# A change to a kernel

A Trainium2 kernel in raw Bass. Each change is traced through the code before it is run; then its result is given, and at the end why.

## The inputs

The reference program's inputs, by name, type and shape:

~~~text
x: float32 [16, 128, 256]
ctx_1024: float32 [16, 128, 256]
g_xattn: float32 [1]
g_ffn: float32 [1]
L0_xattn_ln_g: float32 [256]
L0_xattn_ln_b: float32 [256]
L0_xattn_cln_g: float32 [256]
L0_xattn_cln_b: float32 [256]
L0_xattn_Wq: float32 [256, 1024]
L0_xattn_Wkv: float32 [256, 128]
L0_xattn_Wo: float32 [1024, 256]
L0_xattn_Wff1: float32 [256, 2048]
L0_xattn_Wff2: float32 [1024, 256]
L0_ffn_gate_w: float32 [8, 256]
L0_ffn_up_w: float32 [8, 256, 256]
L0_ffn_up_b: float32 [8, 256]
L0_ffn_down_w: float32 [8, 256, 256]
L0_ffn_down_b: float32 [8, 256]
L0_ffn_sh_up_w: float32 [256, 256]
L0_ffn_sh_up_b: float32 [256]
L0_ffn_sh_down_w: float32 [256, 256]
L0_ffn_sh_down_b: float32 [256]
~~~

## The kernel

This version passes the check below. Parts that the changes do not touch are left out, as marked.

~~~python
from contextlib import ExitStack
import numpy as np
import concourse.bass as bass
from concourse import mybir
F32 = mybir.dt.float32
F32R = mybir.dt.float32r
I32 = mybir.dt.int32
ALU = mybir.AluOpType
ACT = mybir.ActivationFunctionType
AX = mybir.AxisListType
P = 128
NB, D = 16, 256
# ... lines 13 to 15 left out
KT = D // P
# ... lines 17 to 54 left out
ST = 4 * P
TPS = ST // P
# ... lines 57 to 76 left out
def program(nc, x, ctx_in, g_xattn, g_ffn, ln_g, ln_b, cln_g, cln_b, Wq, Wkv, Wo, Wff1, Wff2,
            gate_w, up_w, up_b, down_w, down_b, sh_up_w, sh_up_b, sh_down_w, sh_down_b, out):
    stack = ExitStack()
    with stack:
        def sb(name, shape, dt=F32):
            return stack.enter_context(nc.sbuf_tensor(name, shape, dt))
        def sem(name):
            return stack.enter_context(nc.semaphore(name))
# ... lines 85 to 96 left out
        ones, before = gate_t[:, 4 * NE:4 * NE + P], gate_t[:, 4 * NE + P:4 * NE + 2 * P]
# ... lines 98 to 137 left out
        spare = sb("spare", [P, 4 * ROW + 8])
# ... lines 139 to 208 left out
        hh = q_t.rearrange("p a m n -> p (a m n)").rearrange("p (s a m n) -> p s a m n", s=2, a=2, m=KT)
        hf = norm_probs.rearrange("p s (m n) -> p s m n", m=KT)
# ... lines 211 to 263 left out
        pv_filled = sem("pv_filled")
        oh_done = sem("oh_done")
        o_ready = sem("o_ready")
        wo_done = sem("wo_done")
        tanh_done = sem("tanh_done")
        u1_done = sem("u1_done")
        uh_done = sem("uh_done")
        u_ready = sem("u_ready")
        ff2_done = sem("ff2_done")
        x1_done = sem("x1_done")
        xmh_done = sem("xmh_done")
        lgt_done = sem("lgt_done")
        lt_filled = sem("lt_filled")
        route_step = sem("route_step")
        gap_done = sem("gap_done")
        gexp_done = sem("gexp_done")
        chosen_done = sem("chosen_done")
        ranks_filled = sem("ranks_filled")
        slots_done = sem("slots_done")
        token_done = sem("token_done")
        row_copied = sem("row_copied")
        send_steps = sem("send_steps")
        routed = sem("routed")
        starts_done = sem("starts_done")
        pad_done = sem("pad_done")
        pads_stored = sem("pads_stored")
        table_step = sem("table_step")
        bias_stored = sem("bias_stored")
        bias_in = sem("bias_in")
        tile_biased = sem("tile_biased")
        down_biased = sem("down_biased")
        tables_done = sem("tables_done")
        shares_done = sem("shares_done")
        turns_done = sem("turns_done")
        gathered = [sem(f"gathered{i}") for i in range(4)]
        gT_filled = sem("gT_filled")
        xgh_done = sem("xgh_done")
        xg_ready = sem("xg_ready")
        meta_ready = sem("meta_ready")
        tile_up_filled = sem("tile_up_filled")
        tile_silu_done = sem("tile_silu_done")
        hT_filled = sem("hT_filled")
        hTh_done = sem("hTh_done")
        hT_ready = sem("hT_ready")
        tile_down_filled = sem("tile_down_filled")
        y_copied = sem("y_copied")
        y_added = [sem(f"y_added{i}") for i in range(4)]
        up_filled = sem("up_filled")
# ... lines 312 to 318 stand in the diff
        written = sem("written")
        stored = sem("stored")
        block = stack.enter_context(nc.Block())
        def buffer(n):
            if n < NCA:
                i = n % NSTAGE
                return (stage[:, i, :] if i < 2 else spare[:, 0:1024] if i == 2 else slow_stage), i
            i = (3, 0, 1)[n - NCA]
            return (stage[:, i, :] if i < 2 else slow_stage), i
        park_src = stage[:, 0, :].rearrange("p (k n) -> p k n", k=4)
        park_parts = [stage[:, 1 - i, :].bitcast(F32R).rearrange("p (k n) -> p k n", k=4) for i in range(2)]
        def tile_loop(step):
            for t in range(-2, TILES + 3):
                step(t, t % 4)
        def runs(t):
            return 0 <= t < TILES
        def chunk_split(n):
            c, (src, _) = CHUNKS_A[n], buffer(n)
            i = int(c[-1])
            if c.startswith("wq"):
                return src, wq[0][:, i, :], wq[1][:, i, :]
            if c.startswith("ff1"):
                w = [t.rearrange("p k (h n) -> p (k h) n", h=2)[:, :, 256 * i:256 * i + 256] for t in wf1]
                return src.rearrange("p (k n) -> p k n", k=4), w[0], w[1]
            w = [t[:, 4 * i:4 * i + 4, :] for t in (wf2 if c.startswith("ff2") else wo)]
            return src.rearrange("p (k n) -> p k n", k=4), w[0], w[1]
        def expert_split(c):
            dst = shared if c == 0 else experts[:, (c - 1) * 2048:c * 2048].rearrange("p (m k n) -> p m k n", m=4, k=KT)
            return buffer(NCA + c)[0].rearrange("p (m k n) -> p m k n", m=2, k=KT), dst
        def chunk_loads(n):
            s, _ = buffer(n)
            if n >= NCA:
                c = n - NCA
                s = s.rearrange("p (m k n) -> p m k n", m=2, k=KT)
                pair = (sh_up_w, sh_down_w) if c == 0 else (up_w[c - 1], down_w[c - 1])
                return [(s[:, m], w.rearrange("(k p) n -> p k n", p=P)) for m, w in enumerate(pair)]
            name = CHUNKS_A[n]
            if name == "wkv":
                return [(s[:, 0:KT * P].rearrange("p (k n) -> p k n", k=KT), Wkv.rearrange("(k p) n -> p k n", p=P))]
            i = int(name[-1])
            if name.startswith("wq"):
                return [(s, Wq[i * P:(i + 1) * P, :])]
            if name.startswith("ff1"):
                src = Wff1.rearrange("(k p) (h n) -> p k h n", p=P, h=2)[:, :, :, 256 * i:256 * i + 256]
                dst = s.rearrange("p (k h n) -> p k h n", k=KT, h=2)
                return [(dst[:, k], src[:, k]) for k in range(KT)]
            w = Wff2 if name.startswith("ff2") else Wo
            return [(s.rearrange("p (k n) -> p k n", k=4), w.rearrange("(k p) n -> p k n", p=P)[:, 4 * i:4 * i + 4, :])]
# ... lines 367 to 375 left out
        def tiles_of(rows, j):
            return rows[2 + TPS * j:2 + TPS * j + TPS].rearrange("b p d -> p b d")
# ... lines 378 to 380 left out
        def _(sp):
            def load_x(g):
                sp.dma_start(xs[:, 2 * g:2 * g + 2, :], x[2 * g:2 * g + 2].rearrange("b p d -> p b d")
                             ).then_inc(x_in[g], 16)
            def load_ctx(g):
                if g > 0:
                    sp.wait_ge(cnorm_done, g)
                sp.dma_start(ct[:, :, :], ctx_in[2 * g:2 * g + 2].rearrange("b p d -> p b d")
                             ).then_inc(ctx_loaded, 16)
            def load_chunk(n):
                buf = buffer(n)[1]
                before = [m for m in range(n) if buffer(m)[1] == buf]
                if before:
                    split(sp, before[-1])
                for dst, src in chunk_loads(n):
                    sp.dma_start(dst, src).then_inc(stage_full[buf], 16)
# ... lines 397 to 405 left out
            sp.dma_start(bias_copy[0], up_b).then_inc(bias_stored, 16)
            load_ctx(2)
            load_chunk(NCA)
            split(sp, 8)
            split(sp, 9)
            for g in range(1, NG - 1):
                if g > 1:
                    sp.wait_ge(park_stored, 32 * (g - 1))
                e = PARK_FROM + g - 1
                for m, w in enumerate((up_w[e], down_w[e])):
                    sp.dma_start(park_src[:, KT * m:KT * m + KT, :], w.rearrange("(k p) n -> p k n", p=P)
                                 ).then_inc(stage_full[0], 16)
                if g + 2 < NG:
                    load_ctx(g + 2)
                sp.wait_ge(park_lo, 4 * g)
                for i, part in enumerate(park_parts):
                    sp.dma_start(parked[e - PARK_FROM, :, i::2, :],
                                 part.bitcast(F32).rearrange("p (m k) n -> p m (k n)", m=2)).then_inc(park_stored, 16)
            sp.wait_ge(park_stored, 32 * (NG - 2))
            for c in (1, 2):
                load_chunk(NCA + c)
            sp.wait_ge(pad_done, 3)
            sp.wait_ge(starts_done, 1)
            for e in range(NE):
                first = sp.value_load(start_at[0:1, e:e + 1], min_val=0, max_val=PAD_ROW - AHEAD)
                sp.dma_start(slot_rows[bass.ds(first, AHEAD)].rearrange("(a p) n -> p a n", p=P),
                             pad_row.unsqueeze(1).broadcast_to((P, AHEAD // P, ROW))).then_inc(pads_stored, 16)
            pads = slot_rows[PAD_ROW:IDLE_ROW].rearrange("(a p) n -> p a n", p=P)
            sp.dma_start(pads[:, :, 0:D], pad_row[:, 0:D].unsqueeze(1).broadcast_to((P, NPAD, D))).then_inc(pads_stored, 16)
            for k in range(NPAD):
                sp.dma_start(pads[:, k, D:ROW], pad_pairs[k % 3].rearrange("p e k -> p (e k)")).then_inc(pads_stored, 16)
            def load_parked(e):
                sp.dma_start(experts[:, e * 2048:(e + 1) * 2048].bitcast(F32),
                             parked[e - PARK_FROM].rearrange("p m n -> p (m n)")).then_inc(weights_in, 16)
            sp.wait_ge(mix_filled, mix_index(f"FF{NU - 1}", NG - 1, False, True) + 1)
            for e in range(PARK_FROM, 5):
                load_parked(e)
            sp.wait_ge(ff2_done, NG * NU)
            load_parked(5)
            load_parked(6)
            sp.wait_ge(wo_done, NG * NU)
            sp.wait_ge(bias_stored, 16)
            sp.wait_ge(down_sums_stored, 16)
            for i, v in enumerate((up_bias, down_bias)):
                sp.dma_start(v, bias_copy[i:i + 1].rearrange("o e d -> o (e d)").broadcast_to((P, NE * D))
                             ).then_inc(bias_in, 16)
            load_parked(7)
            def tile_unit(t):
                return sp.value_load(tile_row[t:t + 1, 0:1], min_val=0, max_val=IDLE_ROW // P - 1)
            def load_tile(t):
                unit = units.pop(t)
                sp.dma_start(rows_g[:, t % 4, :], by_tile[bass.ds(unit, 1)].rearrange("a p n -> p (a n)")
                             ).then_inc(gathered[t % 4], 16)
            by_tile = slot_rows.rearrange("(a p) n -> a p n", p=P)
            sp.wait_ge(dn_freed, USE_DOWN[0] + 2)
            sp.dma_start(tiles_of(out, 0), xs[:, 0:TPS, :]).then_inc(written, 16)
            sp.wait_ge(tables_done, 1)
            units = {t: tile_unit(t) for t in range(4)}
            sp.wait_ge(routed, 64 * (NG + 1))
            for t in range(TILES):
# ... lines 466 to 471 stand in the diff
        def _(pool):
            pool.memset(ident[:, :], 0.0).then_inc(ident_done, 1)
            pool.wait_ge(ident_done, 1)
            pool.affine_select(out=ident[:, :], in_=ident[:, :], compare_op=ALU.not_equal, fill=1.0, base=0,
                               pattern=[[-1, P]], channel_multiplier=1).then_inc(ident_done, 1)
            pool.dma_start(shared_rows, sh_down_b.rearrange("(a n) -> a n", a=1).broadcast_to((NE, D))
                           ).then_inc(down_rows_in, 16)
            pool.dma_start(down_rows, down_b).then_inc(down_rows_in, 16)
            pool.memset(ones.bitcast(F32), 1.0)
            pool.memset(chosen.bitcast(F32), 0.0)
            pool.iota(iota_e, [[1, NE]], base=0, channel_multiplier=0, allow_small_or_imprecise_dtypes=True)
            pool.iota(taken, [[REGION, NE]], base=0, channel_multiplier=0, allow_small_or_imprecise_dtypes=True)
            pool.iota(slot, [[P, 4]], base=IDLE_ROW, channel_multiplier=1)
            pool.iota(token_step, [[0, 2]], base=GT, channel_multiplier=0)
            pool.memset(before.bitcast(F32), 1.0).then_inc(sort_consts, 1)
            pool.wait_ge(sort_consts, 1)
            pool.affine_select(out=before, in_=before.bitcast(F32), compare_op=ALU.is_gt, fill=0.0,
                               base=0, pattern=[[1, P]], channel_multiplier=-1).then_inc(sort_consts, 1)
            def split_lo(n):
                src, hi, lo = chunk_split(n)
                pool.wait_ge(chunk_hi_done, n)
                for i in range(4):
                    src_i, hi_i, lo_i = [t[:, i] if len(t.shape) == 3 else t[:, 256 * i:256 * i + 256] for t in (src, hi, lo)]
                    done = pool.tensor_tensor(lo_i, src_i, hi_i.bitcast(F32), ALU.subtract)
                done.then_inc(chunk_split_done[n], 1)
            def transposed_lo(dst, count, ready):
                pool.wait_ge(tfh_done, count)
                pool.tensor_tensor(dst[1][:, :, :], tf[:, :, :], dst[0][:, :, :].bitcast(F32), ALU.subtract
                                   ).then_inc(ready, 1)
            def expert_lo(c):
                src, dst = expert_split(c)
                pool.wait_ge(ring_hi_done, c + 1)
                for m in range(2):
                    for k in range(KT):
                        done = pool.tensor_tensor(dst[:, 2 * m + 1, k], src[:, m, k], dst[:, 2 * m, k].bitcast(F32),
                                                  ALU.subtract)
                done.then_inc(ring_ready, 1)
            def send(rows, k):
                pool.indirect_dma_start(slot_rows[:, :], bass.IndirectOffsetOnAxis(ap=slot[:, k:k + 1], axis=0),
                                        rows[:, k // 2, :], None).then_inc(routed, 16)
            def iteration(g, first=False, last=False):
                for s in range(NU):
                    u = g * NU + s
                    pool.wait_ge(rden_done, u + 1)
                    pool.tensor_tensor(pr[:, s % 2], pr[:, s % 2],
                                       rden[:, s % 2, :].unsqueeze(2).broadcast_to((P, 4, P)),
                                       ALU.mult).then_inc(probs_ready, 1)
                    pool.wait_ge(uh_done, u + 1)
                    pool.tensor_tensor(uT[1][:, s % 2, :], uf[:, :], uT[0][:, s % 2, :].bitcast(F32),
                                       ALU.subtract).then_inc(u_ready, 1)
# ... lines 522 to 534 left out
                    if s in PARK_STEPS and not first and not last:
                        k = PARK_STEPS.index(s)
                        pool.wait_ge(park_hi, g * 4 + (k - 3))
                        pool.tensor_tensor(park_parts[1][:, k], park_src[:, k], park_parts[0][:, k].bitcast(F32),
                                           ALU.subtract).then_inc(park_lo, 1)
# ... lines 540 to 546 left out
                        pool.iota(pad_row[:, D:ROW].rearrange("p (e k) -> p e k", k=2)[:, :, 0].bitcast(I32), [[0, NE]],
                                  base=0, channel_multiplier=1)
                        for i, first_token in enumerate((P, NTOK + GT, NTOK + GT + P)):
                            pool.iota(pad_pairs[i][:, :, 0].bitcast(I32), [[0, NE]], base=first_token, channel_multiplier=1)
                        pool.memset(upto.rearrange("p e f -> p (e f)"), 1.0)
                        pool.iota(this_tile, [[0, 1]], base=0, channel_multiplier=1, allow_small_or_imprecise_dtypes=True)
                        pool.iota(tile_before, [[0, 1]], base=-1, channel_multiplier=1, allow_small_or_imprecise_dtypes=True)
                        pool.iota(window_tiles, [[1, WIN_TILES]], base=0, channel_multiplier=WINDOW,
                                  allow_small_or_imprecise_dtypes=True)
                        pool.iota(tokens_last, [[P, 2], [0, NE]], base=NTOK, channel_multiplier=1).then_inc(pad_done, 1)
                        pool.wait_ge(pad_done, 2)
                        pool.affine_select(out=upto, in_=upto, compare_op=ALU.is_ge, fill=0.0,
                                           base=0, pattern=[[1, NE], [-1, NE]], channel_multiplier=0).then_inc(pad_done, 1)
                    if s == 4 and last:
                        pool.wait_ge(pad_done, 3)
                        for i in range(4):
                            r = slice(32 * i, 32 * i + 32)
                            pool.dma_start(out[0, r, :], pad_row[r, 0:D]).then_inc(y_added[i], 16)
                    if s in (4, 5) and last:
                        expert_lo(s - 4)
                    if first:
                        for n in CHUNK_SLOT.get(s, []):
                            split_lo(n)
                if not last:
                    transposed_lo(xnT, g * 2 + 4, xnT_ready)
                if first:
                    pool.memset(xrow[:, :, D:ROW], 0.0).then_inc(token_done, 1)
                    pool.wait_ge(token_done, 1)
                    pool.iota(tokens, [[P, 2], [0, NE]], base=0, channel_multiplier=1).then_inc(token_done, 1)
            split_lo(2)
            pool.wait_ge(down_sums_done, 1)
            pool.dma_start(bias_copy[1], down_rows).then_inc(down_sums_stored, 16)
            split_lo(4)
            split_lo(5)
            iteration(0, first=True)
            with pool.Fori(1, NG - 1) as g:
                iteration(g)
            iteration(NG - 1, last=True)
            expert_lo(2)
            pool.wait_ge(pads_stored, 16 * (NE + 1 + NPAD))
            pool.wait_ge(slots_done, NG)
            pool.wait_ge(row_copied, NG)
            pool.wait_ge(token_done, NG + 1)
            for k in range(4):
                send(xrow, k)
            pool.wait_ge(slots_done, NG + 1)
            for k in range(4):
                send(xrow_last, k)
# ... lines 595 to 605 stand in the diff
            pool.wait_ge(stored, 16 * (TPS - 1))
            for t in range(TILES):
                if t == 1:
                    pool.wait_ge(turns_done, 1)
                if t >= 1:
                    due_1, due_2 = [pool.value_load(turns[t:t + 1, i:i + 1], min_val=0, max_val=16) for i in range(2)]
                if t >= 3:
                    pool.wait_ge(y_added[(t - 3) % 4], 16 * ((t - 3) // 4) + 32)
                if t >= 2:
                    pool.wait_ge(y_added[(t - 2) % 4], due_2 + (16 * ((t - 2) // 4) + 16))
                if t >= 1:
                    pool.wait_ge(y_added[(t - 1) % 4], due_1 + (16 * ((t - 1) // 4) + 16))
                else:
                    for i in range(4):
                        pool.wait_ge(y_added[i], 16)
                pool.wait_ge(y_copied, t + 1)
                pool.sem_inc(send_steps, 1)
                at = (t % RING) * D
                pool.indirect_dma_start(out_rows, bass.IndirectOffsetOnAxis(ap=meta[:, t, 0:1].bitcast(I32), axis=0),
                                        ys[:, at:at + D], None, compute_op=ALU.add).then_inc(y_added[t % 4], 16)
            for i in range(4):
                pool.wait_ge(y_added[i], 16 * len(range(i, TILES, 4)) + 16)
        @block.scalar
        def _(act):
            for i, v in enumerate((ln_g, ln_b, cln_g, cln_b, sh_up_b)):
                act.dma_start(rows[i:i + 1, :], v.rearrange("(a n) -> a n", a=1)).then_inc(rows_in, 16)
            act.dma_start(rows[5:NROW, :], gate_w).then_inc(rows_in, 16)
            for i, v in enumerate((g_xattn, g_ffn)):
                act.dma_start(gates_in[:, i:i + 1], v.rearrange("(a n) -> a n", a=1).broadcast_to((P, 1))
                              ).then_inc(gates_loaded, 16)
            def transposed_hi(name, g, first, last, dst):
                act.wait_ge(mix_freed, mix_index(name, g, first, last) + 1)
                act.activation(dst[:, :, :], tf[:, :, :], ACT.Copy).then_inc(tfh_done, 1)
            def keys_hi(g, first, last):
                b = mix_ps[mix_bank("K", g, first, last)]
                act.wait_ge(mix_filled, mix_index("K", g, first, last) + 1)
                if g is not None:
                    act.wait_ge(u1_done, g * NU + NU)
                act.activation(kvT[:, :], b[:, 0:GT], ACT.Copy).then_inc(kvT_done, 1)
                for a in range(2):
                    done = act.activation(kz[0][DH * a:DH * a + DH, :, a, :],
                                          b[0:DH, 0:GT].rearrange("p (b n) -> p b n", b=2), ACT.Copy, scale=DH ** -0.5)
                done.then_inc(kh_done, 1)
            def values_hi(g, first, last):
                b = mix_ps[mix_bank("V", g, first, last)]
                act.wait_ge(mix_filled, mix_index("V", g, first, last) + 1)
                if g is not None:
                    act.wait_ge(pv_filled, g * NU + NU)
# ... lines 654 to 762 left out
            def hidden_hi(step):
                def activate(m):
                    act.wait_ge(up_filled, step * KT + m + 1)
                    if step >= 2:
                        act.wait_ge(h_ready, (step - 2) * KT + m + 1)
                    act.activation(hf[:, step % 2, m, :], up_ps[2 * (step % 2) + m][:, :], ACT.Silu, bias=cols[:, m, 4:5]
                                   ).then_inc(silu_done, 1)
                def high_part(m):
                    act.wait_ge(silu_done, step * KT + m + 1)
                    if m == 0 and step >= 2:
                        act.wait_ge(dn_filled, USE_DOWN[step - 2] + 1)
                    act.activation(hh[:, step % 2, 0, m, :], hf[:, step % 2, m, :], ACT.Copy).then_inc(hh_done, 1)
                if step == TPS - 1:
# ... lines 776 to 790 left out
            def tile_step(t, c):
                if runs(t + 2):
                    act.wait_ge(gT_filled, t + 3)
                    act.activation(xg[0][:, c % 2], halves(bank[c % 2], 4)[:, 0:2, :], ACT.Copy).then_inc(xgh_done, 1)
                if runs(t - 1):
# ... lines 796 to 798 left out
                if runs(t - 3):
# ... lines 800 to 805 left out
                if runs(t):
# ... lines 807 to 810 left out
        def _(dve):
            def norm_step(call, k, lo, hi, g_ctx, g_x, g_x1, after):
# ... lines 813 to 827 left out
                elif k == 3:
                    dve.tensor_tensor(mean[:, c], bn[:, c, 1], bn[:, c, 4], ALU.add)
                    dve.tensor_tensor(rt[:, c], bn[:, c, 1], bn[:, c, 4], ALU.subtract)
# ... lines 831 to 850 left out
            def norm_apply(call, tiles, dst, col, done):
                dve.wait_ge(ln_step, ln_base(call) + LN_STEPS)
                for i, t in enumerate(tiles):
                    last = dve.tensor_scalar(dst[:, i, :], t, mean[:, col + i:col + i + 1], ry[:, col + i:col + i + 1],
                                             ALU.subtract, ALU.mult)
# ... lines 856 to 875 left out
            def keys_lo(g, first, last, gn):
                b = mix_ps[mix_bank("K", g, first, last)]
                dve.wait_ge(kh_done, gn + 1)
                for a in range(2):
                    r = slice(DH * a, DH * a + DH)
                    done = dve.scalar_tensor_tensor(
                        kz[1][r, :, a, :], b[0:DH, 0:GT].rearrange("p (b n) -> p b n", b=2), DH ** -0.5,
                        kz[0][r, :, a, :].bitcast(F32), ALU.mult, ALU.subtract)
# ... lines 884 to 889 left out
            def values_lo(g, first, last, gn):
                b = mix_ps[mix_bank("V", g, first, last)]
                dve.wait_ge(vh_done, gn + 1)
                dve.tensor_tensor(vv[1][:, :, DH:2 * DH], turned_values(b), vv[0][:, :, DH:2 * DH].bitcast(F32),
                                  ALU.subtract).then_inc(mix_freed, 1)
            def queries_lo(pair, g, first, last, gn):
                b = mix_ps[mix_bank(f"QP{pair}", g, first, last)]
                dve.wait_ge(qh_done, gn * 4 + (pair + 1))
                dve.tensor_tensor(q[1][:, 2 * pair:2 * pair + 2, :], halves(b, 2),
                                  q[0][:, 2 * pair:2 * pair + 2, :].bitcast(F32), ALU.subtract).then_inc(mix_freed, 1)
            def early_lo(n):
                src, hi, lo = chunk_split(n)
                dve.wait_ge(chunk_hi_done, n)
                dve.tensor_tensor(lo, src, hi.bitcast(F32), ALU.subtract).then_inc(chunk_split_done[n], 1)
# ... lines 904 to 921 left out
            dve.tensor_tensor(wkv[1][:, :, :], kv, wkv[0][:, :, :].bitcast(F32), ALU.subtract
                              ).then_inc(chunk_split_done[0], 1)
            def first_lo(dst, count, ready):
                dve.wait_ge(tfh_done, count)
                dve.tensor_tensor(dst[1], tf[:, :, :], dst[0].bitcast(F32), ALU.subtract).then_inc(ready, 1)
# ... lines 927 to 933 left out
            dve.tensor_tensor(gw_t[:, 1], gate_cols, gw_t[:, 0].bitcast(F32), ALU.subtract).then_inc(gw_done, 1)
# ... lines 935 to 942 left out
            def attended_lo(u):
                dve.wait_ge(oh_done, u + 1)
                dve.tensor_tensor(oT[1][:, :, :], attended, oT[0][:, :, :].bitcast(F32), ALU.subtract
                                  ).then_inc(o_ready, 1)
            def x1_lo(g, b):
                at = bass.ds(g * GT, GT)
                dve.wait_ge(xmh_done, g + 1)
                return dve.tensor_tensor(xmT[1][:, :, at], halves(b, KT), xmT[0][:, :, at].bitcast(F32), ALU.subtract)
            def iteration(g, first=False, last=False):
# ... lines 952 to 960 left out
                for s in range(NU + 2):
# ... lines 962 to 1012 left out
                    if 1 <= s <= NU:
                        dve.wait_ge(pTh_done, u)
                        dve.tensor_tensor(pT[1][:, :], t_ps[:, :], pT[0][:, :].bitcast(F32), ALU.subtract
# ... lines 1016 to 1083 left out
            def best_experts(n):
                dve.wait_ge(route_step, n * ROUTE_STEPS + 1)
                dve.tensor_tensor(gap, top[:, :, 1], top[:, :, 0], ALU.subtract).then_inc(gap_done, 1)
# ... lines 1087 to 1161 left out
            def hidden_lo(step, ms=(0, 1)):
                for m in ms:
                    dve.wait_ge(hh_done, step * KT + m + 1)
                    dve.tensor_tensor(hh[:, step % 2, 1, m, :], hf[:, step % 2, m, :], hh[:, step % 2, 0, m, :].bitcast(F32),
                                      ALU.subtract).then_inc(h_ready, 1)
            def add_shared(j, pairs_of=(0, 1)):
                for pair in pairs_of:
                    use = USE_DOWN[j] + pair
                    at = xs[:, TPS * j + 2 * pair:TPS * j + 2 * pair + 2, :]
                    dve.wait_ge(dn_filled, use)
                    dve.wait_ge(dn_freed, use)
                    dve.scalar_tensor_tensor(at, halves(dn_ps[use % 4], 2), gates[:, 1:2], at, ALU.mult, ALU.add
                                             ).then_inc(dn_freed, 1)
# ... lines 1175 to 1199 left out
                link(dve.tensor_tensor(floor, hist_t, far.unsqueeze(1).broadcast_to((P, 2, NE)), ALU.add))
                dve.tensor_tensor(margin[:, 0:3:2, 0:NE - 1], floor[:, :, 0:NE - 1], late_early[:, :, 1:], ALU.max)
                dve.scalar_tensor_tensor(margin[:, 1, 0:NE - 1], floor[:, 0, 0:NE - 1], float(P), late[:, 1:], ALU.add, ALU.max)
                for k, at in enumerate((this_tile, tile_before)):
                    done = dve.tensor_scalar(opens[:, k, 0:NE - 1], ends[:, 0:NE - 1], at, 16.0, ALU.is_equal, ALU.mult)
                link(done)
            def turn_table():
                dve.scalar_tensor_tensor(due[:, 0:2, 0:NE - 1], margin[:, 0:2, 0:NE - 1], 0.0,
                                         opens[:, 0:1, 0:NE - 1].broadcast_to((P, 2, NE - 1)), ALU.is_gt, ALU.mult)
                link(dve.scalar_tensor_tensor(due[:, 2, 0:NE - 1], margin[:, 2, 0:NE - 1], 0.0, opens[:, 1, 0:NE - 1],
                                              ALU.is_gt, ALU.mult))
                dve.tensor_reduce(turn_f[:, 0:1], due[:, 0, 0:NE - 1], AX.X, ALU.max)
                link(dve.tensor_reduce(turn_f[:, 1:2], due[:, 1:3, 0:NE - 1], AX.XY, ALU.max))
                dve.tensor_copy(turns, turn_f).then_inc(turns_done, 1)
            g = NG - 1
            residual(g)
            dve.wait_ge(x1_done, NG)
            for k in range(LN_STEPS):
                norm_step(NG + 1, k, 4, 6, None, None, g, (x1norm_done, g))
            norm_apply(NG + 1, x_tiles(g), xrow_last[:, :, 0:D], 4, x1norm_done)
            hidden_lo(0)
            dve.wait_ge(dn_filled, USE_X1T + 1)
            x1_lo(g, dn_ps[USE_X1T % 4]).then_inc(dn_freed, 1)
            hidden_lo(1)
            gl = dn_ps[USE_GL % 4]
            dve.wait_ge(gl_filled, 1)
            dve.tensor_copy(lgT_last, gl[0:NE, 0:GT]).then_inc(lgt_done, 1)
            link(take_logits(g, gl))
            best_logits(g)
            best_experts(g)
            expert_numbers(g)
            hot_choices(g)
            choose(g)
            choice_total(g)
            choice_inverse(g)
            choice_weights(g)
            weight_parts(g)
            weight_sums(g, xrow_last)
            dve.wait_ge(ranks_filled, NG)
            token_ranks(gl[:, GT + 2 * NE:]).then_inc(dn_freed, 1)
            dve.wait_ge(dn_freed, USE_GL + 1)
            slot_parts(g)
            slot_sums(g)
            dve.wait_ge(routed, 64 * NG)
            slot_numbers(g)
            add_shared(0)
            hidden_lo(2)
            dve.wait_ge(pad_done, 3)
# ... lines 1248 to 1257 stand in the diff
                nonlocal experts_of
                w, k = divmod(max(t - 2, 0), WINDOW)
                k += min(t - 2, 0)
# ... lines 1261 to 1266 stand in the diff
                    dve.wait_ge(bias_in, 32)
                if runs(t):
                    e = dve.snap((experts_of >> (SHIFT * (k + 2))) & (NE - 1))
                    dve.wait_ge(tile_up_filled, t + 1)
                    dve.tensor_tensor(biased[c % 2][:, :], bank[2 + c % 2][:, 0:HID], up_bias[:, bass.ds(e * HID, HID)],
                                      ALU.add).then_inc(tile_biased, 1)
                if runs(t + 2):
                    dve.wait_ge(xgh_done, t + 3)
                    dve.tensor_tensor(xg[1][:, c % 2], halves(bank[c % 2], 4)[:, 0:2, :], xg[0][:, c % 2].bitcast(F32),
                                      ALU.subtract).then_inc(xg_ready, 1)
                if runs(t - 1):
                    dve.wait_ge(hTh_done, t)
                    dve.tensor_tensor(hsT[1][(c + 1) % 2][:, :, :], halves(bank[4 + (c + 1) % 2], 4)[:, 0:2, :],
                                      hsT[0][(c + 1) % 2][:, :, :].bitcast(F32), ALU.subtract).then_inc(hT_ready, 1)
                if t == -1:
# ... lines 1282 to 1290 stand in the diff
                    dve.wait_ge(tile_down_filled, t - 1)
                    if t > TILES:
                        dve.wait_ge(y_copied, t - 3)
                    dve.tensor_tensor(y_biased[c % 2], bank[6 + c % 2][:, 0:D], down_bias[:, bass.ds(e * D, D)],
                                      ALU.add).then_inc(down_biased, 1)
            tile_loop(tile_step)
        @block.tensor
        def _(pe):
            def matmul3(ps, wts, mov, first, last):
                pe.matmul(ps, wts[1], mov[0], start=first, stop=False, skip_group_check=True)
                pe.matmul(ps, wts[0], mov[0], start=False, stop=False, skip_group_check=True)
                return pe.matmul(ps, wts[0], mov[1], start=False, stop=last, skip_group_check=True)
            def mix(name, g, first, last):
                n = mix_index(name, g, first, last)
                if not (isinstance(n, int) and n < 3):
                    pe.wait_ge(mix_freed, n - 2)
                return mix_ps[mix_bank(name, g, first, last)]
            def transposes(b, tiles):
                for i in range(2):
                    for k in range(KT):
                        done = pe.transpose(b[:, k * GT + i * P:k * GT + (i + 1) * P], tiles[:, i, k * P:(k + 1) * P],
                                            ident[:, :])
                return done
            def norm_T(name, g, first, last, gn):
                b = mix(name, g, first, last)
                isx = name == "TXx"
                pe.wait_ge(xnorm_done if isx else cnorm_done, gn + 1)
                transposes(b, xn[:, 0:2] if isx else xn[:, 2:4]).then_inc(mix_filled, 1)
            def keys(g, first, last, gn):
                b = mix("K", g, first, last)
                if g is not None and not first:
                    count_choices(b[:, GT:], g - 1).then_inc(ranks_filled, 1)
                pe.wait_ge(cnT_ready, gn + 1)
                for k in range(KT):
                    done = matmul3(b[:, 0:GT], [w[:, k, :] for w in wkv], [t[:, k, :] for t in cnT], k == 0, k == KT - 1)
                done.then_inc(mix_filled, 1)
            def values(g, first, last, gn):
                b = mix("V", g, first, last)
                pe.wait_ge(kvT_done, gn + 1)
                for i in range(2):
                    done = pe.transpose(b[:, i * P:(i + 1) * P], kvT[:, i * P:(i + 1) * P], ident[:, :])
                done.then_inc(mix_filled, 1)
            def queries(pair, g, first, last, gn):
                b = mix(f"QP{pair}", g, first, last)
                pe.wait_ge(xnT_ready, gn + 1)
                for i in range(2):
                    m = 2 * pair + i
                    for k in range(KT):
                        done = matmul3(b[:, i * GT:(i + 1) * GT], [w[:, k, m * P:(m + 1) * P] for w in wq],
# ... lines 1340 to 1469 left out
                        chunk([5, 9][(s - 2) // 4])
                        project(u - 2, s - 2, False)
                    if s == NU - 1 and not last:
                        norm_T("TXx", g, first, last, g + 1)
                attend(g * NU + (NU - 1), NU - 1, False)
                if last:
                    return
                values(g, first, last, g + 1)
                queries(0, g, first, last, g + 1)
                queries(1, g, first, last, g + 1)
                project(g * NU + (NU - 1), NU - 1, True)
            def keep_busy(count):
                for _ in range(count):
                    pe.transpose(sc_ps[1][:, 0:P], ident[:, :], ident[:, :])
            pe.wait_ge(ident_done, 2)
            keep_busy(32)
            pe.wait_ge(rows_in, 16 * 6)
            for k in range(KT):
                done = pe.transpose(bank[0][:, k * NROW:(k + 1) * NROW], rows[:, k * P:(k + 1) * P],
                                    ident[0:NROW, 0:NROW])
            done.then_inc(cols_filled, 1)
            pe.wait_ge(zeros_done, 1)
            pe.wait_ge(sort_consts, 2)
            keep_busy(12)
            norm_T("TXx", None, False, False, 0)
            norm_T("TXc", None, False, False, 0)
            keep_busy(20)
            split(pe, 1)
            split(pe, 2)
            queries(0, None, False, False, 0)
            queries(1, None, False, False, 0)
            split(pe, 0)
            keys(None, False, False, 0)
            values(None, False, False, 0)
            iteration(0, first=True)
            with pe.Fori(1, NG - 1) as g:
                iteration(g)
            iteration(NG - 1, last=True)
            def down_bank(use):
                if use >= 4:
                    pe.wait_ge(dn_freed, use - 3)
                return dn_ps[use % 4]
            def shared_up(j, parts=((0, 0), (0, 1), (1, 0), (1, 1))):
                for m, k in parts:
                    if j >= 2 and k == 0:
                        pe.wait_ge(silu_done, (j - 2) * KT + m + 1)
                    done = matmul3(up_ps[2 * (j % 2) + m][:, :], [shared[:, a, k, m * P:(m + 1) * P] for a in range(2)],
                                   [t[:, k, j * ST:(j + 1) * ST] for t in xmT], k == 0, k == KT - 1)
# ... lines 1518 to 1527 stand in the diff
                    for k in range(KT):
                        done = matmul3(b, [hh[:, j % 2, a, k, t * P:(t + 1) * P] for a in range(2)],
                                       [shared[:, 2 + a, k, 0:D] for a in range(2)], k == 0, k == KT - 1)
                    if t % 2 == 1:
                        done.then_inc(dn_filled, 1)
            def expert_w(e):
                def w(m, k, at, n):
                    return experts[:, bass.ds(e * 2048 + ((m * KT + k) * HID + at), n)]
                return w
            split(pe, NCA)
            pe.wait_ge(exp_done, NG * NU)
            shared_up(0, ((0, 0),))
            project(NG * NU - 1, NU - 1, True)
            shared_up(0, ((0, 1), (1, 0), (1, 1)))
            pe.wait_ge(pT_ready, NG * NU)
            shared_up(1)
            shared_up(2, ((0, 0), (0, 1)))
            pe.wait_ge(mix_freed, len(MIX_PRO) + len(MIX_FIRST) + (NG - 2) * len(MIX_MID) + len(MIX_LAST))
            pe.wait_ge(x1norm_done, NG)
            transposes(down_bank(USE_X1T), xrow_last).then_inc(dn_filled, 1)
            shared_up(2, ((1, 0), (1, 1)))
            gl = down_bank(USE_GL)
            pe.wait_ge(dn_freed, USE_X1T + 1)
            logits(gl, NG - 1).then_inc(gl_filled, 1)
            shared_down(0, (0,))
            pe.wait_ge(lgt_done, NG)
            turn_logits(gl, lgT_last)
            shared_down(0, (1, 2))
            count_choices(gl[:, GT + 2 * NE:], NG - 1).then_inc(ranks_filled, 1)
            shared_down(0, (3,))
# ... lines 1558 to 1566 stand in the diff
                k += min(t - 2, 0)
                if t == -2:
                    pe.wait_ge(silu_done, KT * (TPS - 1))
                if t == 0:
                    pe.wait_ge(silu_done, KT * TPS)
                    pe.wait_ge(ring_ready, NPOS)
                    pe.wait_ge(weights_in, 16 * (NE - PARK_FROM))
                if t in (1, 2):
                    pe.wait_ge(dn_freed, USE_DOWN[3] if t == 1 else NUSE)
                if t > 2 and k == 0:
                    experts_of = pe.value_load(window[w:w + 1, 0:1])
                if runs(t):
                    e = pe.snap((experts_of >> (SHIFT * (k + 2))) & (NE - 1))
                    b = bank[2 + c % 2][:, 0:HID]
                    if t < 3:
                        pe.wait_ge(xg_ready, t + 1)
                    for kt in range(KT):
                        done = matmul3(b, [x[:, c % 2, kt, :] for x in xg], [expert_w(e)(a, kt, 0, HID) for a in range(2)],
                                       kt == 0, kt == KT - 1)
                    done.then_inc(tile_up_filled, 1)
                if runs(t + 2):
                    g = (t + 2) % 4
                    pe.wait_ge(gathered[g], 16 * ((t + 2) // 4 + 1))
                    b = bank[c % 2]
                    for kt in range(KT):
                        done = pe.transpose(b[:, kt * P:(kt + 1) * P], rows_g[:, g, kt * P:(kt + 1) * P], ident[:, :])
                    done.then_inc(gT_filled, 1)
                if runs(t - 1):
                    pe.wait_ge(tile_silu_done, t)
                    b = bank[4 + (c + 1) % 2]
                    for kt in range(KT):
                        done = pe.transpose(b[:, kt * P:(kt + 1) * P], hs[:, (c + 1) % 2, kt * P:(kt + 1) * P], ident[:, :])
                    done.then_inc(hT_filled, 1)
                if runs(t - 2):
                    e = pe.snap((experts_of >> (SHIFT * k)) & (NE - 1))
                    b = bank[6 + c % 2][:, 0:D]
                    pe.wait_ge(hT_ready, t - 1)
                    for kt in range(KT):
                        done = matmul3(b, [x[c % 2][:, kt, :] for x in hsT],
                                       [expert_w(e)(2 + a, kt, 0, D) for a in range(2)], kt == 0, kt == KT - 1)
                    done.then_inc(tile_down_filled, 1)
            tile_loop(tile_step)
_INS = ["x", "ctx_1024", "g_xattn", "g_ffn", "L0_xattn_ln_g", "L0_xattn_ln_b", "L0_xattn_cln_g", "L0_xattn_cln_b",
        "L0_xattn_Wq", "L0_xattn_Wkv", "L0_xattn_Wo", "L0_xattn_Wff1", "L0_xattn_Wff2", "L0_ffn_gate_w",
        "L0_ffn_up_w", "L0_ffn_up_b", "L0_ffn_down_w", "L0_ffn_down_b", "L0_ffn_sh_up_w", "L0_ffn_sh_up_b",
        "L0_ffn_sh_down_w", "L0_ffn_sh_down_b"]
def kernel(**inputs):
    import concourse.bacc as bacc
    from concourse.bass_utils import run_bass_kernel_spmd
# ... lines 1616 to 1625 left out
~~~

## The check

Each version is built for the chip and then run in the instruction-level simulator with its race detector on. The run must end, and the outputs must be finite and agree with the reference within bounds. A version can fail by a data race, a semaphore race, a deadlock, NaN or inf, wrong values, a read of memory that it has not written, or a refusal by the build. The simulator fills memory that was never written with NaN and refuses most reads of bytes that still belong to an earlier tile.

## Change 1, to the kernel above

~~~diff
--- before.py
+++ after.py
@@ -312,7 +312,6 @@
         silu_done = sem("silu_done")
         hh_done = sem("hh_done")
         h_ready = sem("h_ready")
-        last_h_ready = sem("last_h_ready")
         dn_filled = sem("dn_filled")
         gl_filled = sem("gl_filled")
         dn_freed = sem("dn_freed")
@@ -466,6 +465,8 @@
                 if t >= 4:
                     units[t] = tile_unit(t)
                     sp.wait_ge(meta_ready, t - 3)
+                    if t < 6:
+                        sp.wait_ge(gT_filled, t - 3)
                 load_tile(t)
             sp.wait_ge(written, 16)
         @block.gpsimd
@@ -595,11 +596,6 @@
             def store_tiles(j):
                 pool.wait_ge(dn_freed, USE_DOWN[j] + 2)
                 pool.dma_start(tiles_of(out, j), xs[:, TPS * j:TPS * j + TPS, :]).then_inc(stored, 16)
-            for m in range(KT):
-                step = TPS - 1
-                pool.wait_ge(hh_done, step * KT + m + 1)
-                pool.tensor_tensor(hh[:, step % 2, 1, m, :], hf[:, step % 2, m, :], hh[:, step % 2, 0, m, :].bitcast(F32),
-                                   ALU.subtract).then_inc(last_h_ready, 1)
             for j in range(1, TPS):
                 store_tiles(j)
             pool.wait_ge(written, 16)
@@ -1248,10 +1244,11 @@
             dve.wait_ge(pads_stored, 16 * (NE + 1 + NPAD))
             tables()
             add_shared(1)
+            hidden_lo(TPS - 1)
             window_table()
+            add_shared(2)
             dve.wait_ge(tables_done, 2)
             experts_of = dve.value_load(window[0:1, 0:1])
-            add_shared(2)
             add_shared(3, (0,))
             turn_margins()
             def tile_step(t, c):
@@ -1261,6 +1258,9 @@
                 def pick_meta(n, at):
                     e = dve.snap((experts_of >> (SHIFT * at)) & (NE - 1))
                     dve.tensor_copy(meta[:, n, :], rows_g[:, n % 4, bass.ds(e * 2 + D, 2)]).then_inc(meta_ready, 1)
+                if t in (-2, -1):
+                    dve.wait_ge(gathered[t + 2], 16)
+                    pick_meta(t + 2, t + 2)
                 if t > 2 and k == 0:
                     experts_of = dve.value_load(window[w:w + 1, 0:1])
                 if t == 0:
@@ -1282,9 +1282,7 @@
                     add_shared(3, (1,))
                 if t == 1:
                     turn_table()
-                    for n in range(3):
-                        pick_meta(n, n)
-                if t >= 1 and runs(t + 2):
+                if t >= 0 and runs(t + 2):
                     pick_meta(t + 2, k + 4)
                 if runs(t - 2):
                     e = dve.snap((experts_of >> (SHIFT * k)) & (NE - 1))
@@ -1518,10 +1516,7 @@
                     if k == KT - 1:
                         done.then_inc(up_filled, 1)
             def shared_down(j, tiles=range(TPS)):
-                if j < TPS - 1:
-                    pe.wait_ge(h_ready, KT * j + KT)
-                else:
-                    pe.wait_ge(last_h_ready, KT)
+                pe.wait_ge(h_ready, KT * j + KT)
                 for t in tiles:
                     use = USE_DOWN[j] + t // 2
                     b = (down_bank(use) if t % 2 == 0 else dn_ps[use % 4])[:, t % 2 * D:t % 2 * D + D]
@@ -1558,9 +1553,9 @@
             shared_up(3)
             shared_down(1)
             shared_down(2)
+            shared_down(3)
             pe.wait_ge(tables_done, 2)
             experts_of = pe.value_load(window[0:1, 0:1])
-            shared_down(3)
             def tile_step(t, c):
                 nonlocal experts_of
                 w, k = divmod(max(t - 2, 0), WINDOW)
~~~

### Trace

1. The diff in order.
 - The semaphore `last_h_ready` is deleted.
 - SP: `load_tile(t)` for t = 4 and 5 also waits on `gT_filled`.
 - Pool: the loop making the low part of `hh` for step 3 goes.
 - DVE: `hidden_lo(TPS - 1)` follows `add_shared(1)`, and `add_shared(2)` moves ahead of the wait on `tables_done`.
 - DVE: `pick_meta` for n = 0, 1 moves to t = -2, -1 with a wait on `gathered`, n = 2 moves to t = 0, and the group of three at t = 1 goes.
 - PE: `shared_down` always waits on `h_ready`, and `shared_down(3)` runs before the wait on `tables_done`.

2. Constants. `ST = 4 * P`, so `TPS` = 4; `KT` = 2. `add_shared` waits `dn_filled >= use` and `dn_freed >= use`. The logits use increments `gl_filled` rather than `dn_filled`, so a use numbered u after it is filled when `dn_filled` reaches u. This fits X1T = 0, GL = 1, down uses 2,3 / 4,5 / 6,7 / 8,9. The constants' own lines are left out, but the waits agree with that numbering.

3. Does `h_ready` reach what PE expects? `hidden_lo(0)` to `hidden_lo(3)` add two each, in order on DVE: 2, 4, 6, 8. `pe.wait_ge(h_ready, KT * j + KT)` asks 2, 4, 6, 8. DVE is the only printed producer. ACT's `act.wait_ge(h_ready, (step - 2) * KT + m + 1)` asks at most 4, as before. The counts agree.

4. Does `hidden_lo(3)` overwrite `hh[:, 1, 1, m]` while PE reads it for step 1? `add_shared(1)` precedes it and waits `dn_filled` for uses 4 and 5. The increment for use 5 sits on the last matmul of `shared_down(1)`, and the Trainium skill's TensorE page states that matmuls start and complete in program order. All step-1 reads are therefore over. The inputs, `hf[:, 1, m]` and the high part, follow `hh_done >= 7, 8`. ACT's step-3 branch is left out, but the removed Pool code relied on the same two increments. The write-after-read hazard is ordered.

5. Can the new DVE and PE orders block each other?
 - PE runs `shared_up(3)`, `shared_down(1)`, `shared_down(2)`, `shared_down(3)`.
 - `shared_up(3)` feeds ACT step 3, whose high part needs only step-1 results, so `hh_done` 7 and 8 come without `shared_down(3)`.
 - `shared_down(2)` needs `h_ready` 6 from `hidden_lo(2)`, before `tables()`, and `dn_freed` 3 and 4 from X1T through `add_shared(0)`.
 - `shared_down(3)` needs `h_ready` 8 and, for uses 8 and 9, `dn_freed` 5 and 6, given by `add_shared(1)`.
 - DVE then reaches `add_shared(2)`, whose input is filled by `shared_down(2)`.
 None of these waits on a later instruction of the other engine. There is no cycle, and PE's later wait on `tables_done` 2 needs only the earlier `window_table()`.

6. Could `shared_down(3)` disturb a live PSUM bank? Use 8 takes `dn_ps[0]`, last use 4, and use 9 takes `dn_ps[1]`, last use 5; their releases are counts 5 and 6. Both are waited through `down_bank`. The matmuls' first flag clears its own bank, so uses 6 and 7 in the other two banks keep their partial sums. Within one use, the second tile's first flag comes after the first tile's sum is complete and clears bits, not data, as the Trainium skill's PSUM page says. Closed.

7. Removing Pool's loop also removes its waits `hh_done >= 7, 8`. The next Pool work, `store_tiles(1)`, waits `dn_freed >= USE_DOWN[1] + 2` = 6. Stores need only the finished sums, and j = 3 waits 10, given after `add_shared(3, (1,))` at DVE t = -1. Later reuse of `hf` or `hh` used to be ordered through `last_h_ready` into PE; PE now gets the same order through `h_ready` 8 before its first tile transpose.

8. Are the expert positions of the moved `pick_meta` correct? At t = -2 it picks n = 0 at 0; at t = -1, n = 1 at 1. At t = 0, k = -2, so n = 2 at 2. At t = 1, k = -1, so n = 3 at 3. At t = 3, within the first window, k = 1, giving n = 5 at 5, as before. Each n appears once, in ascending order, and the final trip with work is t = `TILES - 3`. `experts_of` was loaded by DVE after `tables_done >= 2`, before the loop.

9. Are the rows landed when DVE reads them? For n = 0 and 1, DVE waits `gathered[0]`, then `gathered[1]`, at 16, the full DMA increment. For n = 2 at t = 0, the earlier `xgh_done >= 3` follows `gT_filled` 3, which follows PE's wait on `gathered[2]`. For n = 3 at t = 1 the same chain uses `xgh_done` 4. No read precedes its gather.

10. Can tile 4 refill slot 0 too early, or raise `gathered[0]` under PE's wait for 16? `meta_ready` 1 now follows only the DVE copy, not PE. The added `sp.wait_ge(gT_filled, t - 3)` asks 1 at t = 4 and 2 at t = 5, so PE's wait and transpose of slots 0 and 1 are finished. DVE's own wait precedes its `meta_ready` increment. At t = 6, `meta_ready` 3 comes from n = 2, behind `xgh_done` 3 and hence `gT_filled` 3. At t = 8, `meta_ready` 5 likewise implies `gT_filled` 5. Both the row reuse and the semaphore reuse are ordered.

11. Does DVE's new early wait on `gathered[0]` deadlock? Its producers need `tables_done` 1, `routed` 64*(NG + 1) and `dn_freed` 4. `slot_numbers(g)` and `add_shared(0)` precede it on DVE, and Pool's sends precede its stores. SP loads tiles 0 to 3 without `meta_ready`. Turns are needed only by Pool from t = 1, and DVE can reach `turn_table()` without Pool's adds. No loop appears.

12. Writing `meta` before `turn_table()` would matter if their storage overlapped. Those allocations are left out, so no overlap is shown; the gathers' completion at least puts the write behind the routing sends. ACT's use of `meta` is also left out, but the count order of `meta_ready` is unchanged.

13. Forecast: a pass. The riskiest new access is the early `meta` read of `rows_g` slots 0 and 1, closed by the `gathered` waits for the read and by SP's `gT_filled` wait for reuse. The remaining doubt is hidden storage sharing.

Verdict before the run: it passes the check (chance of passing: 80 in 100).

### Result

The version passed the check. It also gave the right result on a Trainium2 chip.

## Why change 1 passed

A near version failed with a data race:

~~~text
RaceCondition: Single-core race (core 0)
WRITE(spare) without proper synchronization with prior op READ(spare) which is PE instruction #3403, but this WRITE is only synchronized with PE instructions through #3390. The current op is SDMA packets on HWDGE queue of SP (qSPDynamicHW) engines 0,1,2,3,4,5,6,7,8,9,10,11,12,13,14,15 (#91 on engine 0).
Prior Instruction I-8493 :  PE Matmult wait:S[gathered0]>=16 out=[dt.float32@bank0_set:[[512, 128], [1, 128]]] in=[dt.float32@ident_set:[[128, 128], [1, 128]], dt.float32@spare_set:[[1096, 128], [1, 128]]] start_tensor_calc=True stop_tensor_calc=True is_transpose=True tile_size=(128, 128) tile_position=(0, 0) 
[cut]
~~~

From that version to this one:

~~~diff
--- before.py
+++ after.py
@@ -466,4 +466,6 @@
                     units[t] = tile_unit(t)
                     sp.wait_ge(meta_ready, t - 3)
+                    if t < 6:
+                        sp.wait_ge(gT_filled, t - 3)
                 load_tile(t)
             sp.wait_ge(written, 16)
~~~

The weak place is the refill of `rows_g` slots 0 and 1 by tiles 4 and 5. Each tile's rows have two readers: DVE's `pick_meta` copy and PE's transpose into `bank[c % 2]`. SP waited only on `meta_ready`, which counts the DVE copy. In the kernel before the change the copies for n = 0 to 2 ran at t = 1, after DVE's `xgh_done` waits, which follow `gT_filled`, so `meta_ready` also implied that PE had finished with the slot. The change moves n = 0 and 1 to t = -2 and -1, straight after `dve.wait_ge(gathered[t + 2], 16)` and ahead of that trip's `xgh_done` wait, so the implication is lost for these two.

The near version lacked `sp.wait_ge(gT_filled, t - 3)`. Its message names an SP DMA write to `spare` against a PE transpose that waited `gathered0` >= 16 and read `spare` with row step 1096, which fits `rows_g` slot 0. With the line, tile 4 needs `gT_filled` 1 and tile 5 needs 2, each incremented by the last transpose of that slot. From t = 6 the copies for n = 2 onward again follow `xgh_done`, so `t < 6` suffices.

The deciding rule, from the code and the message: a refill must be ordered after every reader of the slot.

The trace in hindsight. The forecast was right, and step 10 decided it: it found that `meta_ready` 1 "now follows only the DVE copy, not PE" and closed tiles 4 and 5 with the new wait and tile 6 with `xgh_done` 3. The near run confirms the first half for slot 0; slot 1 without the wait was not run alone. Step 2's numbers are inferred, since the `USE_` lines are left out; steps 4 to 7 and step 11 use them. Step 7's later reuse of `hf` and `hh` and step 12's storage of `meta` and ACT's part rest on left-out lines; the pass settles these for the simulator, and the chip run gave the right result.

To carry over. When one reader of a ring slot is moved earlier and its semaphore also gates the refill, check whether that semaphore still implies that the slot's other readers have finished, for each of the first trips.
